# A change to a kernel

A Trainium2 kernel in raw Bass. Each change is traced through the code before it is run; then its result is given, and at the end why.

## The inputs

The reference program's inputs, by name, type and shape:

~~~text
x: float32 [4, 512, 1024]
ctx_4096: float32 [4, 64, 1024]
mask_BxS2_ik0: int32 [4, 64]
L0_xattn_lora_B: float32 [8, 1024, 64]
L0_xattn_router_W: float32 [8, 1024]
L0_xattn_router_b: float32 [8]
L1_xattn_Wq: float32 [1024, 1024]
L1_xattn_bq: float32 [1024]
L1_xattn_Wk: float32 [1024, 1024]
L1_xattn_bk: float32 [1024]
L1_xattn_Wv: float32 [1024, 1024]
L1_xattn_bv: float32 [1024]
L1_xattn_Wo: float32 [1024, 1024]
L1_xattn_bo: float32 [1024]
L1_xattn_ln_g: float32 [1024]
L1_xattn_ln_b: float32 [1024]
~~~

## The kernel

This version passes the check below. Parts that the changes do not touch are left out, as marked.

~~~python
from contextlib import ExitStack
import concourse.bass as bass
from concourse import mybir
F32 = mybir.dt.float32
F32R = mybir.dt.float32r
I32 = mybir.dt.int32
U8 = mybir.dt.uint8
ALU = mybir.AluOpType
ACT = mybir.ActivationFunctionType
AX_X = mybir.AxisListType.X
P = 128
NB = 4
TOK = 512
H = 1024
KC = H // P
U = 256
UB = TOK // U
TU = U // P
CB = UB * KC
NH = 32
HD = H // NH
HPC = P // HD
V = 64
R = 64
NR = 8
RC = NR * R // P
LOG = R + NR
SCALE = float(HD) ** -0.5
LORA_SCALE = 32.0 / R
FAR = 3.0e38
# ... lines 31 to 36 stand in the diff
    if not isinstance(value, int) or value > 0:
        eng.wait_ge(sem, value)
def xattn_kernel(nc, xT, ctxT, mask, BT, rWT, rb, WqT, bq, WkT, bk, WvT, bv, WoT, bo, ln_g, ln_b, out):
    x_v = xT.rearrange("b (k p) t -> b p k t", p=P)
    w_v = {n: w.rearrange("(k p) n -> p k n", p=P) for n, w in
           (("q", WqT), ("k", WkT), ("v", WvT), ("o", WoT), ("B", BT))}
# ... lines 43 to 48 stand in the diff
    with ExitStack() as ctx:
        def sb(name, shape, dt=F32, stack=ctx):
            return stack.enter_context(nc.sbuf_tensor(name, shape, dt))
        def sem(name):
            return ctx.enter_context(nc.semaphore(name))
        ident = sb("ident", [P, P])
        bq_c = sb("bq_c", [P, KC])
        bk_c = sb("bk_c", [P, KC])
        bv_c = sb("bv_c", [P, KC])
        eps_c = sb("eps_c", [P, 1])
        mask_i = sb("mask_i", [P, NB * V], I32)
# ... lines 60 to 75 stand in the diff
        kbd_hi = sb("kbd_hi", [P, KC, HPC * V], F32R)
        kbd_lo = sb("kbd_lo", [P, KC, HPC * V], F32R)
        vbd_hi = sb("vbd_hi", [P, KC, 2, P], F32R)
        vbd_lo = sb("vbd_lo", [P, KC, 2, P], F32R)
        region3 = ExitStack()
        x_sb = [sb(f"x_sb{u}", [P, KC, U], F32, region3) for u in range(2)]
        u_hi = sb("u_hi", [P, RC, U], F32R, region3)
        u_lo = sb("u_lo", [P, RC, U], F32R, region3)
        t_sb = [sb(f"t_sb{k}", [P, U], F32, region3) for k in range(2)]
        pos = [sb(f"pos{k}", [P, U], F32, region3) for k in range(2)]
        neg = [sb(f"neg{k}", [P, U], F32, region3) for k in range(2)]
        finite = [sb(f"finite{k}", [P, U], U8, region3) for k in range(2)]
        region3.close()
        region3 = ExitStack()
        s_sb = [sb(f"s_sb{k}", [P, TU * HPC, V], F32, region3) for k in range(4)]
        p_hi = [sb(f"p_hi{k}", [P, 2, U], F32R, region3) for k in range(2)]
        p_lo = [sb(f"p_lo{k}", [P, 2, U], F32R, region3) for k in range(2)]
        q_hi = [sb(f"q_hi{k}", [P, U], F32R, region3) for k in range(4)]
        q_lo = [sb(f"q_lo{k}", [P, U], F32R, region3) for k in range(4)]
        q_raw = [sb(f"q_raw{k}", [P, 2, U], F32, region3) for k in range(2)]
# ... lines 96 to 102 stand in the diff
        a_rhs = sb("a_rhs", [P, KC, LOG], F32, region4)
        hn_sb = [sb(f"hn_sb{k}", [P, TU, 2 * P], F32, region4) for k in range(2)]
        q_sb = [sb(f"q_sb{k}", [P, 2, U], F32, region4) for k in range(2)]
        bo_b = sb("bo_b", [P, H], F32, region4)
        rb_b = sb("rb_b", [P, NR], F32, region4)
        a_sb = sb("a_sb", [P, TU, R], F32, region4)
        lg = sb("lg", [P, TU, NR], F32, region4)
        lg_max = sb("lg_max", [P, TU], F32, region4)
        lg_sum = sb("lg_sum", [P, TU], F32, region4)
# ... lines 112 to 124 stand in the diff
        mask_b = sb("mask_b", [P, V])
        stats = sb("stats", [P, 2, 6])
# ... lines 127 to 132 left out
        ps = ctx.enter_context(nc.psum_tensor("ps", [P, 8, 512], F32))
        ps_al = ps[:, 0, 0:TU * LOG].rearrange("p (t n) -> p t n", t=TU)
        ps_u = [ps[:, 1, :], ps[:, 2, :]]
        ps_up = [ps[:, 3, 0:U], ps[:, 4, 0:U]]
        ps_hn = [ps[:, 5, 0:U], ps[:, 2, 0:U]]
        ps_q = [ps[:, 6, 0:U], ps[:, 7, 0:U]]
        ps_kv = [ps[:, 6, :], ps[:, 7, :]]
        ps_s = [ps[:, 0, :], ps[:, 1, :]]
        ps_t = [ps[:, 2, :].rearrange("p (g n) -> p g n", g=2), ps[:, 3, :].rearrange("p (g n) -> p g n", g=2)]
# ... lines 142 to 149 stand in the diff
        mask_step, a_step = sem("mask_step"), sem("a_step")
        k_mm, k_out, v_mm, v_out = sem("k_mm"), sem("k_out"), sem("v_mm"), sem("v_out")
        al_mm, route, route_exp = sem("al_mm"), sem("route"), sem("route_exp")
        u_ready, ut_mm, uhi_done, ulo_done = sem("u_ready"), sem("ut_mm"), sem("uhi_done"), sem("ulo_done")
        up_mm, t_ready, f_ready = sem("up_mm"), sem("t_ready"), sem("f_ready")
        sign_step, sign_ready, h_ready = sem("sign_step"), sem("sign_ready"), sem("h_ready")
        hhi_done, hlo_done = sem("hhi_done"), sem("hlo_done")
        hn_mm, hn_copied = sem("hn_mm"), sem("hn_copied")
# ... lines 158 to 164 stand in the diff
        qhi_done, qlo_done = sem("qhi_done"), sem("qlo_done")
        s_mm, s_scaled, min_done = sem("s_mm"), sem("s_scaled"), sem("min_done")
        exp_done, inv_done, p_ready = sem("exp_done"), sem("inv_done"), sem("p_ready")
        sub_done, sum_done = sem("sub_done"), sem("sum_done")
        pt_mm, phi_done, plo_done = sem("pt_mm"), sem("phi_done"), sem("plo_done")
        pv_mm, chi_done, clo_done = sem("pv_mm"), sem("chi_done"), sem("clo_done")
        o_mm, z_ready, bn_done, ag_done = sem("o_mm"), sem("z_ready"), sem("bn_done"), sem("ag_done")
# ... lines 172 to 178 stand in the diff
        def phase_a_over(eng):
            for k in range(2):
                eng.wait_ge(q_stored[k], 16 * ALL // 4)
# ... lines 182 to 192 stand in the diff
                    else:
                        stages[what](i, p)
        def run_phase_a(eng, stages):
            for p in range(UB):
                run_unit_a(0, p, stages)
            with eng.Fori(1, NB) as i:
                for p in range(UB):
                    run_unit_a(i, p, stages)
            run_unit_a(NB - 1, UB, stages)
        def run_phase_b(eng, step):
# ... lines 203 to 205 left out
            with eng.Fori(2, NB) as i:
                for m in range(CB):
# ... lines 208 to 214 stand in the diff
        block = ctx.enter_context(nc.Block())
# ... lines 216 to 236 stand in the diff
            def store_h(i, p, g):
                wait(sp, hn_copied, i * CB + KC * p + 2 * g + 2)
                sp.dma_start(hn_pairs[i, p, g], hn_sb[g % 2][:]).then_inc(hn_stored[g % 2], 16)
            def store_q(i, p, g):
# ... lines 241 to 283 stand in the diff
                sp.dma_start(q_raw[g % 2][:].rearrange("p a n -> p (a n)"), q_d[i, p, g]).then_inc(q_in[g % 2], 16)
            def load_res(i, n):
                wait(sp, out_stored[n % 4], 16 * (i + n // 4))
                sp.dma_start(z_sb[n % 4][:], hn_tiles[4 * i + n]).then_inc(res_in[n % 4], 16)
# ... lines 288 to 303 stand in the diff
                        (load_res if load else store_out)(i, n)
            run_phase_b(sp, step)
            for k in range(4):
                sp.wait_ge(out_stored[k], 16 * NB)
        @block.tensor
        def _(pe):
            def three(dst, pairs, first=True, last=True):
                n = len(pairs)
                for j, (lh, ll, rh, rl) in enumerate(pairs):
                    pe.matmul(dst, lh, rh, start=(first and j == 0), stop=False)
                    pe.matmul(dst, lh, rl, start=False, stop=False)
                    mm = pe.matmul(dst, ll, rh, start=False, stop=(last and j == n - 1))
                return mm
            def a_and_logits(i, p):
                wait(pe, x_in[p], 16 * (i + 1))
                wait(pe, route, 7 * (UB * i + p))
                for t in range(TU):
                    for k in range(KC):
                        mm = pe.matmul(ps_al[:, t, :], x_sb[p][:, k, t * P:(t + 1) * P], a_rhs[:, k, :],
                                       start=(k == 0), stop=(k == KC - 1))
                mm.then_inc(al_mm, 1)
            def u_transposed(i, p):
                for t in range(TU):
                    n = TU * p + t
                    wait(pe, u_ready, TU * UB * i + n + 1)
                    wait(pe, ulo_done, TU * UB * i + n - 1)
                    wait(pe, hn_copied, i * CB + KC * p)
                    for j in range(RC):
                        mm = pe.transpose(ps_u[t][:, j * P:(j + 1) * P],
                                          u_sb[t][:].rearrange("p n r -> p (n r)")[:, j * P:(j + 1) * P], ident[:])
                    mm.then_inc(ut_mm, 1)
            def h_rows(i, m):
                wait(pe, h_ready, i * CB + m + 1)
                wait(pe, hn_copied, i * CB + m - 1)
                for t in range(TU):
                    mm = pe.transpose(ps_hn[m % 2][:, t * P:(t + 1) * P], h_t[m % 4][:, t * P:(t + 1) * P], ident[:])
                mm.then_inc(hn_mm, 1)
            def update(i, m):
                c = m % KC
                wait(pe, ulo_done, TU * UB * i + TU * (m // KC + 1))
                wait(pe, t_ready, i * CB + m - 1)
                cols = slice(c * P, (c + 1) * P)
                three(ps_up[c % 2], [(b_hi[:, j, cols], b_lo[:, j, cols], u_hi[:, j, :], u_lo[:, j, :])
                                     for j in range(RC)]).then_inc(up_mm, 1)
# ... lines 348 to 352 left out
            def query(i, m):
                c, u = m % KC, (m // KC) % UB
                wait(pe, hlo_done, i * CB + KC * (m // KC + 1))
                wait(pe, q_copied, i * CB + m - 1)
                cols = slice(c * P, (c + 1) * P)
# ... lines 358 to 364 stand in the diff
            def expand(i, p):
                u_transposed(i, p)
                if isinstance(i, int) and i == 0:
                    pe.wait_ge(stage_lo, RC)
# ... lines 369 to 399 stand in the diff
                wait(pe, klo_done, 8 * i + 8 * (m // CB) + (8 if c >= 4 else 4))
                wait(pe, s_scaled, i * CB + m - 1)
                for t in range(TU):
                    rows = slice(t * P, (t + 1) * P)
                    mm = three(ps_s[c % 2][:, t * 256:(t + 1) * 256],
                               [(q_hi[c % 4][:, rows], q_lo[c % 4][:, rows], kbd_hi[:, c, :], kbd_lo[:, c, :])])
                mm.then_inc(s_mm, 1)
            def p_transposed(i, m):
# ... lines 408 to 410 left out
                for g in range(2):
                    for t in range(TU):
                        mm = pe.transpose(ps_t[c % 2][:, g, t * P:(t + 1) * P],
                                          s_sb[c % 4][:, HPC * t + 2 * g:HPC * t + 2 * g + 2, :].rearrange("p h v -> p (h v)"),
                                          ident[:])
                mm.then_inc(pt_mm, 1)
# ... lines 417 to 423 left out
            def projection(i, n, part):
                u, t, half = (n // 4) % UB, (n % 4) // 2, n % 2
# ... lines 426 to 429 left out
                rows, cols = slice(t * P, (t + 1) * P), slice(half * 512, (half + 1) * 512)
                mm = three(ps_o[n % 2], [(act_hi[u][:, k, rows], act_lo[u][:, k, rows], w_hi[:, k, cols], w_lo[:, k, cols])
                                         for k in range(4 * part, 4 * part + 4)], first=(part == 0), last=(part == 1))
                if part == 1:
                    mm.then_inc(o_mm, 1)
            def step(i, m):
# ... lines 436 to 439 left out
                group, part = output_group(m)
                if live(i, group, 8):
                    if isinstance(i, int) and i == 0 and group == 0 and part == 0:
                        pe.wait_ge(stage_lo, RC + 2 * KC)
                    projection(i, group, part)
                if live(i, m - 6, CB):
# ... lines 446 to 448 left out
        def _(dve):
            dve.wait_ge(ctx_in, 16)
            for n in range(3):
                if n >= 1:
                    dve.wait_ge(a_step, n)
                dve.tensor_tensor(a_rhs[:, :, 0:R], ctx_t[:, :, 0:R] if n == 0 else a_rhs[:, :, 0:R],
                                  ctx_t[:, :, (n + 1) * R:(n + 2) * R], ALU.add).then_inc(a_step, 1)
            def split_low(n):
                dst = b_lo[:, n, :] if n < RC else w_lo[:, (n - RC) % KC, :]
                src = b_hi[:, n, :] if n < RC else w_hi[:, (n - RC) % KC, :]
                dve.wait_ge(stage_hi, n + 1)
                dve.tensor_tensor(dst, stage[n % 4][:], src, ALU.subtract).then_inc(stage_lo, 1)
            def mask_addend():
                flat = mask_f[:].rearrange("p b v -> p (b v)")
                dve.wait_ge(small_in, 112)
                dve.tensor_scalar(flat, mask_i[:], 0.0, None, ALU.not_equal).then_inc(mask_step, 1)
                dve.wait_ge(mask_step, 1)
                dve.tensor_reduce(n_set[:], mask_f[:], AX_X, ALU.add).then_inc(mask_step, 1)
                dve.wait_ge(mask_step, 2)
                dve.reciprocal(n_inv[:], n_set[:]).then_inc(mask_step, 1)
# ... lines 469 to 472 left out
                dve.tensor_tensor(mask_f[:], mask_f[:], n_set[:].unsqueeze(2).to_broadcast([P, NB, V]), ALU.add).then_inc(mask_step, 1)
            def router(i, p):
                done = 7 * (UB * i + p)
                bc = [P, TU, NR]
                wait(dve, al_mm, UB * i + p + 1)
                wait(dve, u_ready, TU * (UB * i + p))
                dve.tensor_tensor(lg[:], ps_al[:, :, R:LOG], rb_b[:].unsqueeze(1).to_broadcast(bc), ALU.add).then_inc(route, 1)
                dve.tensor_copy(a_sb[:], ps_al[:, :, 0:R]).then_inc(route, 1)
                wait(dve, route, done + 2)
                dve.tensor_reduce(lg_max[:], lg[:], AX_X, ALU.max).then_inc(route, 1)
                wait(dve, route, done + 3)
                dve.tensor_tensor(lg[:], lg[:], lg_max[:].unsqueeze(2).to_broadcast(bc), ALU.subtract).then_inc(route, 1)
                wait(dve, route_exp, UB * i + p + 1)
                dve.tensor_reduce(lg_sum[:], lg[:], AX_X, ALU.add).then_inc(route, 1)
                wait(dve, route, done + 5)
                dve.reciprocal(lg_inv[:], lg_sum[:]).then_inc(route, 1)
                wait(dve, route, done + 6)
                dve.tensor_tensor(w_sb[:], lg[:], lg_inv[:].unsqueeze(2).to_broadcast(bc), ALU.mult).then_inc(route, 1)
# ... lines 491 to 493 left out
            def u_low(i, p):
                for t in range(TU):
                    wait(dve, uhi_done, TU * (UB * i + p) + t + 1)
# ... lines 497 to 501 left out
            def add_x(i, m):
                c, u = m % KC, m // KC
                wait(dve, up_mm, i * CB + m + 1)
                wait(dve, sign_ready, i * CB + m - 1)
                wait(dve, h_ready, i * CB + m - 1)
# ... lines 507 to 512 left out
            def keep_finite(i, m):
# ... lines 514 to 516 left out
                dve.copy_predicated(h_t[m % 4][:], finite[m % 2][:], t_sb[m % 2][:]).then_inc(h_ready, 1)
            def h_low(i, m):
                wait(dve, hhi_done, i * CB + m + 1)
                dve.tensor_tensor(act_lo[m // KC][:, m % KC, :], h_t[m % 4][:], act_hi[m // KC][:, m % KC, :],
                                  ALU.subtract).then_inc(hlo_done, 1)
            def copy_h_rows(i, m):
# ... lines 523 to 525 left out
                dve.tensor_tensor(hn_sb[c // 2 % 2][:, :, P * (c % 2):P * (c % 2) + P],
                                  ps_hn[c % 2].rearrange("p (t n) -> p t n", t=TU),
                                  bo_b[:, c * P:(c + 1) * P].unsqueeze(1).to_broadcast([P, TU, P]), ALU.add).then_inc(hn_copied, 1)
            def update(i, m):
# ... lines 530 to 532 left out
                    h_low(i, m - 2)
                if c >= 1:
# ... lines 535 to 542 stand in the diff
                keep_finite(i, m)
                copy_h_rows(i, m - 2)
                h_low(i, m)
# ... lines 546 to 564 stand in the diff
                for j in range(HPC):
                    rows, cols = slice(HD * j, HD * j + HD), slice(V * j, V * j + V)
                    dve.tensor_tensor(kbd_lo[rows, cs, cols], k_b[rows, cs, :], kbd_hi[rows, cs, cols],
                                      ALU.subtract).then_inc(klo_done, 1)
            def v_low(i, half):
                cs = slice(4 * half, 4 * half + 4)
                wait(dve, vhi_done, 8 * i + 4 * half + 4)
                for s in range(2):
                    for g in range(2):
                        rows, cols = slice(64 * s, 64 * s + 64), slice(64 * g + HD * s, 64 * g + HD * s + HD)
                        dve.tensor_tensor(vbd_lo[rows, cs, g, cols], v_b[rows, cs, g, :], vbd_hi[rows, cs, g, cols],
# ... lines 576 to 579 left out
            def scale_and_min(i, m):
# ... lines 581 to 584 left out
                dve.scalar_tensor_tensor(s_sb[c % 4][:], ps_s[c % 2].rearrange("p (h v) -> p h v", v=V), -SCALE,
# ... lines 586 to 605 left out
            def residual(i, n):
                t, half = n // 2, n % 2
# ... lines 608 to 610 left out
                dve.tensor_tensor(z, ps_o[half], z, ALU.add).then_inc(z_ready, 1)
# ... lines 612 to 614 left out
                dve.bn_stats(stats[:, half, :], z).then_inc(bn_done, 1)
# ... lines 616 to 631 left out
            def step(i, m):
                p, c = m // KC, m % KC
                if live(i, m - 2, CB):
                    scale_and_min(i, m - 2)
                if live(i, m - 3, CB):
                    inverse(i, m - 3)
                if live(i, m - 7, CB):
                    ctx_low(i, m - 7)
                if live(i, m - 5, CB):
                    p_low(i, m - 5)
                if m == 1:
                    set_mask(i)
# ... lines 644 to 649 stand in the diff
                                      (6, moments, 2 * (p - 2) + 1), (7, newton, 2 * (p - 2) + 1)):
                    if c == at and live(i, n, 4):
# ... lines 652 to 654 left out
        def _(act):
            act.preload_act_table_set("natural_log_exp_and_others")
            def split_high(n):
                dst = b_hi[:, n, :] if n < RC else w_hi[:, (n - RC) % KC, :]
                act.wait_ge(stage_in[n % 4], 16 * (n // 4 + 1))
                act.activation(dst, stage[n % 4][:], ACT.Copy).then_inc(stage_hi, 1)
            def router_exp(i, p):
                wait(act, route, 7 * (UB * i + p) + 4)
                act.activation(lg[:], lg[:], ACT.Exp).then_inc(route_exp, 1)
                if isinstance(i, int) and i == 0 and p == 0:
                    for n in range(RC):
                        split_high(n)
            def u_high(i, p):
                wait(act, up_mm, i * CB + KC * p)
                for t in range(TU):
                    wait(act, ut_mm, TU * (UB * i + p) + t + 1)
                    act.activation(u_hi[:, :, t * P:(t + 1) * P], ps_u[t].rearrange("p (j n) -> p j n", j=RC),
                                   ACT.Copy).then_inc(uhi_done, 1)
            def h_high(i, m):
                wait(act, h_ready, i * CB + m + 1)
                wait(act, q_mm, i * CB + KC * (m // KC - 1))
                act.activation(act_hi[m // KC][:, m % KC, :], h_t[m % 4][:], ACT.Copy).then_inc(hhi_done, 1)
            def copy_q(i, m):
                c = m % KC
                wait(act, q_mm, i * CB + m + 1)
                wait(act, q_stored[c // 2 % 2], i * 64 + 32 * (m // KC) + 16 * (c // 4))
                act.activation(q_sb[c // 2 % 2][:, c % 2, :], ps_q[c % 2], ACT.Identity, bias=bq_c[:, c:c + 1]).then_inc(q_copied, 1)
# ... lines 682 to 711 stand in the diff
                        rows, cols = slice(64 * s, 64 * s + 64), slice(64 * g + HD * s, 64 * g + HD * s + HD)
                        act.activation(vbd_hi[rows, cs, g, cols], v_b[rows, cs, g, :], ACT.Copy).then_inc(vhi_done, 1)
# ... lines 714 to 718 left out
            def exponential(i, m):
                wait(act, min_done, i * CB + m + 1)
                wait(act, inv_done, i * CB + m - 1)
                for h in range(ACT_HEADS):
                    act.activation(s_sb[m % 4][:, h, :], s_sb[m % 4][:, h, :], ACT.Exp, bias=s_min[m % 2][:, h:h + 1],
                                   scale=-1.0, accum_out=s_sum[m % 2][:, h:h + 1]).then_inc(exp_done, 1)
                rest = s_sb[m % 4][:, ACT_HEADS:, :]
                wait(act, sub_done, i * CB + m + 1)
                act.activation(rest, rest, ACT.Exp, scale=-1.0).then_inc(exp_done, 1)
# ... lines 728 to 731 left out
            def ctx_high(i, m):
                c, u = m % KC, (m // KC) % UB
# ... lines 734 to 736 left out
                act.activation(act_hi[u][:, c, :], ps_v[c % 2], ACT.Identity, bias=bv_c[:, c:c + 1]).then_inc(chi_done, 1)
            def inverse_deviation(i, n):
                wait(act, ag_done, 4 * i + n + 1)
                act.activation(log_var[:], mv[:, 1:2], ACT.Ln, bias=eps_c[:, 0:1]).then_inc(log_done, 1)
# ... lines 741 to 743 left out
            def normalise(i, n):
                z = z_sb[n % 4]
                wait(act, offset_done, 4 * i + n + 1)
                act.activation(z[:], z[:], ACT.Identity, bias=offset[:, 0:1], scale=rstd[:, 0:1]).then_inc(norm_done, 1)
            def step(i, m):
                p, c = m // KC, m % KC
                if live(i, m, CB):
                    q_high(i, m)
                if live(i, m - 7, CB):
# ... lines 753 to 763 stand in the diff
                        stage_(i, n)
            run_phase_b(act, step)
        @block.gpsimd
        def _(pool):
# ... lines 768 to 772 left out
            def expand(i, p):
                for t in range(TU):
                    wait(pool, route, 7 * (UB * i + p) + 7)
                    wait(pool, ut_mm, TU * (UB * i + p) + t - 1)
                    pool.tensor_tensor(u_sb[t][:], a_sb[:, t, :].unsqueeze(1).to_broadcast([P, NR, R]),
                                       w_sb[:, t, :].unsqueeze(2).to_broadcast([P, NR, R]), ALU.mult).then_inc(u_ready, 1)
            def signs(i, m):
                wait(pool, sign_step, 2 * (i * CB + m) + 2)
                wait(pool, hn_mm, i * CB + m - 3)
                wait(pool, hlo_done, i * CB + m - 3)
# ... lines 783 to 795 stand in the diff
                                   ALU.subtract).then_inc(qlo_done, 1)
            def normalise_p(i, m):
                wait(pool, inv_done, i * CB + m + 1)
                pool.tensor_tensor(s_sb[m % 4][:], s_sb[m % 4][:],
                                   s_inv[m % 2][:].unsqueeze(2).to_broadcast([P, TU * HPC, V]), ALU.mult).then_inc(p_ready, 1)
            def subtract_min(i, m):
                rest = s_sb[m % 4][:, ACT_HEADS:, :]
                wait(pool, min_done, i * CB + m + 1)
                pool.tensor_tensor(rest, rest, s_min[m % 2][:, ACT_HEADS:].unsqueeze(2).to_broadcast(
# ... lines 805 to 810 stand in the diff
                cols = slice(half * 512, (half + 1) * 512)
                wait(pool, gain_done, 8 * i + 2 * n + half + 1)
                pool.tensor_tensor(z_sb[n % 4][:, cols], z_sb[n % 4][:, cols], lb_b[:, cols], ALU.add).then_inc(out_ready, 1)
            def step(i, m):
                p, c = m // KC, m % KC
                if live(i, m, CB):
                    q_low(i, m)
                if live(i, m - 2, CB):
                    subtract_min(i, m - 2)
                if live(i, m - 3, CB):
                    normalise_p(i, m - 3)
                for at, stage_, n, half in (
# ... lines 823 to 826 left out
                    if c == at and live(i, n, 4):
                        stage_(i, n, half)
# ... lines 829 to 857 left out
~~~

## The check

Each version is built for the chip and then run in the instruction-level simulator with its race detector on. The run must end, and the outputs must be finite and agree with the reference within bounds. A version can fail by a data race, a semaphore race, a deadlock, NaN or inf, wrong values, a read of memory that it has not written, or a refusal by the build. The simulator fills memory that was never written with NaN and refuses most reads of bytes that still belong to an earlier tile.

## Change 1, to the kernel above

~~~diff
--- before.py
+++ after.py
@@ -31,6 +31,8 @@
 ACT_HEADS = 4
 EXPS = ACT_HEADS + 1
 EPS = 1e-5
+REGION_3 = max(2 * KC * U + 2 * RC * U + 6 * U + 2 * U // 4, 4 * TU * HPC * V + 8 * U + 8 * U + 4 * U + 2 * KC * V)
+REGION_4 = max(4 * U + 2 * NR * R + KC * LOG + 8 * P * TU + H + NR + TU * (R + 2 * NR + 3) + 64, 2 * H)
 def live(i, n, per):
     return n < per and (not isinstance(i, int) or i * per + n >= 0)
 def wait(eng, sem, value):
@@ -43,6 +45,10 @@
     ctx_v = ctxT.rearrange("(k p) v -> p k v", p=P)
     hn_d = nc.dram_tensor("h_rows", (NB, UB, U, H), F32, kind="Internal").ap()
     q_d = nc.dram_tensor("q_cols", (NB, UB, KC // 2, P, 2 * U), F32, kind="Internal").ap()
+    k_d = nc.dram_tensor("keys", (NB, P, KC, V), F32, kind="Internal").ap()
+    v_d = nc.dram_tensor("values", (NB * V, H), F32, kind="Internal").ap()
+    k_chunks = k_d.rearrange("b p c v -> c p b v")
+    v_heads = v_d.rearrange("(b v) (c s d) -> b s v c d", v=V, s=2, d=HD)
     hn_pairs = hn_d.rearrange("b u (t p) (g n) -> b u g p t n", p=P, n=2 * P)
     hn_tiles = hn_d.rearrange("b u (t p) n -> (b u t) p n", p=P)
     out_v = out.rearrange("b (t p) n -> (b t) p n", p=P)
@@ -60,16 +66,22 @@
         mask_f = sb("mask_f", [P, NB, V])
         n_set = sb("n_set", [P, NB])
         n_inv = sb("n_inv", [P, NB])
+        act_hi = [sb("act_hi0", [P, KC, U], F32R)]
+        act_lo = [sb("act_lo0", [P, KC, U], F32R)]
         with ExitStack() as s:
             ctx_t = sb("ctx_t", [P, KC, NB * V], F32, s)
-        act_hi, act_lo = [], []
-        for u in range(2):
-            act_hi.append(sb(f"act_hi{u}", [P, KC, U], F32R))
-            act_lo.append(sb(f"act_lo{u}", [P, KC, U], F32R))
+        act_hi.append(sb("act_hi1", [P, KC, U], F32R))
+        act_lo.append(sb("act_lo1", [P, KC, U], F32R))
+        HK = KC // 2
+        wk_raw, wv_raw = [], []
+        with ExitStack() as s:
+            wk_raw.append(sb("wk_raw0", [P, HK, H], F32, s))
+            wv_raw.append(sb("wv_raw0", [P, HK, H], F32, s))
         w_hi = sb("w_hi", [P, KC, H], F32R)
+        with ExitStack() as s:
+            wk_raw.append(sb("wk_raw1", [P, HK, H], F32, s))
+            wv_raw.append(sb("wv_raw1", [P, HK, H], F32, s))
         w_lo = sb("w_lo", [P, KC, H], F32R)
-        with ExitStack() as s:
-            wk_raw = sb("wk_raw", [P, KC, H], F32, s)
         with ExitStack() as s:
             b_hi = sb("b_hi", [P, RC, H], F32R, s)
             b_lo = sb("b_lo", [P, RC, H], F32R, s)
@@ -96,7 +108,7 @@
         k_b = sb("k_b", [P, KC, V], F32, region3)
         v_b = sb("v_b", [P, KC, 2, HD], F32, region3)
         region3.close()
-        wv_raw = sb("wv_raw", [P, KC, H])
+        sb("region3", [P, REGION_3], F32)
         region4 = ExitStack()
         h_t = [sb(f"h_t{k}", [P, U], F32, region4) for k in range(4)]
         u_sb = [sb(f"u_sb{k}", [P, NR, R], F32, region4) for k in range(2)]
@@ -112,13 +124,15 @@
         lg_inv = sb("lg_inv", [P, TU], F32, region4)
         w_sb = sb("w_sb", [P, TU, NR], F32, region4)
         region4.close()
-        k_all = sb("k_all", [P, NB + 1, KC, V])
-        v_all = sb("v_all", [P, NB + 1, KC * 2, HD])
-        g_b = sb("g_b", [P, H])
-        lb_b = sb("lb_b", [P, H])
+        with ExitStack() as s:
+            g_b = sb("g_b", [P, H], F32, s)
+            lb_b = sb("lb_b", [P, H], F32, s)
+        sb("region4", [P, REGION_4], F32)
         with ExitStack() as s:
             stage = [sb(f"stage{k}", [P, H], F32, s) for k in range(4)]
         z_sb = [sb(f"z_sb{k}", [P, H]) for k in range(4)]
+        k_sb = [sb(f"k_sb{k}", [P, NB * V]) for k in range(2)]
+        v_sb = sb("v_sb", [P, H // 2])
         s_min = [sb(f"s_min{k}", [P, TU * HPC]) for k in range(2)]
         s_sum = [sb(f"s_sum{k}", [P, TU * HPC]) for k in range(2)]
         s_inv = [sb(f"s_inv{k}", [P, TU * HPC]) for k in range(2)]
@@ -142,8 +156,9 @@
         ps_v = [ps[:, 4, 0:U], ps[:, 5, 0:U]]
         ps_o = [ps[:, 6, :], ps[:, 7, :]]
         ident_set, ident_ready = sem("ident_set"), sem("ident_ready")
-        small_in, ctx_in, ctx_again = sem("small_in"), sem("ctx_in"), sem("ctx_again")
-        wk_in, wv_in = sem("wk_in"), sem("wv_in")
+        small_in, ctx_in, router_in = sem("small_in"), sem("ctx_in"), sem("router_in")
+        wk_in, wv_in = [sem(f"wk_in{k}") for k in range(2)], [sem(f"wv_in{k}") for k in range(2)]
+        k_stored, v_stored = [sem(f"k_stored{k}") for k in range(2)], sem("v_stored")
         stage_in = [sem(f"stage_in{k}") for k in range(4)]
         stage_hi, stage_lo = sem("stage_hi"), sem("stage_lo")
         x_in = [sem(f"x_in{u}") for u in range(2)]
@@ -158,7 +173,7 @@
         hn_stored = [sem(f"hn_stored{k}") for k in range(2)]
         q_mm, q_copied = sem("q_mm"), sem("q_copied")
         q_stored = [sem(f"q_stored{k}") for k in range(2)]
-        gain_in, zeroed, kv_in = sem("gain_in"), sem("zeroed"), sem("kv_in")
+        gain_in, zeroed, k_in, v_in = sem("gain_in"), sem("zeroed"), sem("k_in"), sem("v_in")
         khi_done, klo_done, vhi_done, vlo_done = sem("khi_done"), sem("klo_done"), sem("vhi_done"), sem("vlo_done")
         mask_set = sem("mask_set")
         q_in = [sem(f"q_in{k}") for k in range(2)]
@@ -172,7 +187,6 @@
         log_done, guess_done, nudge_done = sem("log_done"), sem("guess_done"), sem("nudge_done")
         rstd_done, offset_done, norm_done = sem("rstd_done"), sem("offset_done"), sem("norm_done")
         gain_done, out_ready = sem("gain_done"), sem("out_ready")
-        spare_set = sem("spare_set")
         res_in = [sem(f"res_in{k}") for k in range(4)]
         out_stored = [sem(f"out_stored{k}") for k in range(4)]
         ALL = NB * CB
@@ -182,11 +196,15 @@
                 eng.wait_ge(hn_stored[k], 16 * ALL // 4)
         UNIT_A = ["route", "q0", "q1", "expand", "q2", "u0", "u1", "q3", "u2", "q4", "u3", "u4", "q5", "u5",
                   "q6", "u6", "u7", "flush", "q7", "rows"]
+        KEYS_VALUES = ((0, 1), (2,), (3,), (4, 5), (6,), (7,), (8,), (9, 10, 11))
         def run_unit_a(i, p, stages):
             for what in UNIT_A:
                 if what[0] == "q":
                     if live(i, p - 1, UB):
                         stages["query"](i, KC * (p - 1) + int(what[1]))
+                    else:
+                        for group in KEYS_VALUES[int(what[1])]:
+                            stages["project"](group)
                 elif live(i, p, UB):
                     if what[0] == "u":
                         stages["update"](i, KC * p + int(what[1]))
@@ -208,7 +226,7 @@
                     step(i, m)
             for m in range(CB, 2 * CB + 6):
                 step(NB - 1, m)
-        PLACE = (("k", 0, 0), ("k", 2, 1), ("v", 3, 0), ("v", 6, 1))
+        PLACE = (("k", 1, 0), ("k", 2, 1), ("v", 3, 0), ("v", 6, 1))
         def output_group(m):
             p, c = m // KC, m % KC
             return (4 * (p - 1), c % 2) if c >= 6 else (4 * (p - 2) + 1 + c // 2, c % 2)
@@ -216,21 +234,33 @@
         @block.sync
         def _(sp):
             sp.dma_start(ctx_t[:], ctx_v).then_inc(ctx_in, 16)
-            sp.dma_start(a_rhs[:, :, R:LOG], rWT.rearrange("(k p) n -> p k n", p=P)).then_inc(small_in, 16)
+            sp.dma_start(a_rhs[:, :, R:LOG], rWT.rearrange("(k p) n -> p k n", p=P)).then_inc(router_in, 16)
+            sp.dma_start(rb_b[:], rb.unsqueeze(0).to_broadcast([P, NR])).then_inc(router_in, 16)
             sp.dma_start(x_sb[0][:], x_v[0, :, :, 0:U]).then_inc(x_in[0], 16)
-            sp.dma_start(rb_b[:], rb.unsqueeze(0).to_broadcast([P, NR])).then_inc(small_in, 16)
-            for n in range(RC):
-                sp.dma_start(stage[n][:], w_v["B"][:, n, :]).then_inc(stage_in[n], 16)
             for dst, src in ((bq_c, bq), (bk_c, bk), (bv_c, bv)):
                 sp.dma_start(dst[:], src).then_inc(small_in, 16)
             sp.dma_start(mask_i[:], mask.rearrange("b v -> (b v)").unsqueeze(0).to_broadcast([P, NB * V])).then_inc(small_in, 16)
+            for k in range(2):
+                sp.dma_start(wk_raw[k][:], w_v["k"][:, HK * k:HK * (k + 1), :]).then_inc(wk_in[k], 16)
+            for n in range(RC):
+                sp.dma_start(stage[n][:], w_v["B"][:, n, :]).then_inc(stage_in[n], 16)
             sp.dma_start(bo_b[:], bo.unsqueeze(0).to_broadcast([P, H])).then_inc(small_in, 16)
+            for k in range(2):
+                sp.dma_start(wv_raw[k][:], w_v["v"][:, HK * k:HK * (k + 1), :]).then_inc(wv_in[k], 16)
             sp.dma_start(x_sb[1][:], x_v[0, :, :, U:2 * U]).then_inc(x_in[1], 16)
             def load_weight(n, src):
                 sp.wait_ge(stage_lo, n - 3)
                 sp.dma_start(stage[n % 4][:], src).then_inc(stage_in[n % 4], 16)
-            for k in range(KC):
+            for k in range(4):
                 load_weight(RC + k, w_v["q"][:, k, :])
+            def store_group(n):
+                if n < KC:
+                    sp.wait_ge(k_out, n + 1)
+                    sp.dma_start(k_chunks[n], k_sb[n % 2][:].rearrange("p (b v) -> p b v", b=NB)).then_inc(k_stored[n % 2], 16)
+                else:
+                    t, half = (n - KC) // 2, n % 2
+                    sp.wait_ge(v_out, n - KC + 1)
+                    sp.dma_start(v_d[t * P:(t + 1) * P, half * (H // 2):(half + 1) * (H // 2)], v_sb[:]).then_inc(v_stored, 16)
             def load_x(i, p):
                 wait(sp, t_ready, i * CB + KC * (p + 1))
                 sp.dma_start(x_sb[p][:], x_v[i + 1, :, :, p * U:(p + 1) * U]).then_inc(x_in[p], 16)
@@ -241,43 +271,47 @@
                 wait(sp, q_copied, i * CB + KC * p + 2 * g + 2)
                 dst = q_d[i, p, g] if p >= 0 else q_d[i - 1, UB - 1, g]
                 sp.dma_start(dst, q_sb[g % 2][:].rearrange("p a n -> p (a n)")).then_inc(q_stored[g % 2], 16)
-            def batch_a(i, last):
-                for p in range(UB):
-                    q = live(i, p - 1, UB)
-                    for g in range(KC // 2):
-                        if q:
-                            store_q(i, p - 1, g)
-                        if g >= 1:
-                            store_h(i, p, g - 1)
-                    store_h(i, p, 3)
-                    if not last:
-                        load_x(i, p)
-            batch_a(0, False)
-            with sp.Fori(1, NB - 1) as i:
-                batch_a(i, False)
-            batch_a(NB - 1, True)
-            sp.wait_ge(up_mm, ALL)
-            sp.dma_start(wk_raw[:], w_v["k"]).then_inc(wk_in, 16)
-            sp.wait_ge(q_mm, ALL - KC)
-            sp.dma_start(ctx_t[:], ctx_v).then_inc(ctx_again, 16)
-            sp.wait_ge(h_ready, ALL)
-            sp.dma_start(wv_raw[:], w_v["v"]).then_inc(wv_in, 16)
+            def unit_a(i, p, last):
+                for g in range(KC // 2):
+                    store_q(i, p - 1, g)
+                    if g >= 1:
+                        store_h(i, p, g - 1)
+                store_h(i, p, 3)
+                if not last:
+                    load_x(i, p)
+            for n in range(7):
+                store_group(n)
+            store_h(0, 0, 0)
+            store_group(7)
+            for k in range(4, KC):
+                load_weight(RC + k, w_v["q"][:, k, :])
+            store_group(8)
+            store_h(0, 0, 1)
+            store_h(0, 0, 2)
+            for n in range(9, KC + 4):
+                store_group(n)
+            store_h(0, 0, 3)
+            load_x(0, 0)
+            unit_a(0, 1, False)
             for k in range(4):
                 load_weight(RC + KC + k, w_v["o"][:, k, :])
+            with sp.Fori(1, NB - 1) as i:
+                for p in range(UB):
+                    unit_a(i, p, False)
+            for p in range(UB):
+                unit_a(NB - 1, p, True)
             for g in range(KC // 2):
                 store_q(NB - 1, UB - 1, g)
-            for k in range(4, KC):
-                load_weight(RC + KC + k, w_v["o"][:, k, :])
             phase_a_over(sp)
-            sp.dma_start(g_b[:], ln_g.unsqueeze(0).to_broadcast([P, H])).then_inc(gain_in, 16)
-            sp.dma_start(lb_b[:], ln_b.unsqueeze(0).to_broadcast([P, H])).then_inc(gain_in, 16)
-            sp.wait_ge(v_mm, 4)
-            sp.wait_ge(k_out, KC)
+            for k in range(2):
+                sp.wait_ge(k_stored[k], 16 * KC // 2)
+            sp.wait_ge(v_stored, 16 * 4)
             def load_kv(i):
                 wait(sp, klo_done, 8 * i)
                 wait(sp, vlo_done, 8 * i)
-                sp.dma_start(k_b[:], k_all[:, i, :, :]).then_inc(kv_in, 16)
-                sp.dma_start(v_b[:].rearrange("p c s d -> p (c s) d"), v_all[:, i, :, :]).then_inc(kv_in, 16)
+                sp.dma_start(k_b[:], k_d[i]).then_inc(k_in, 16)
+                for s in range(2):
+                    sp.dma_start(v_b[64 * s:64 * s + 64, :, :, :].rearrange("p c g d -> p (c g) d"), v_heads[i, s]).then_inc(v_in, 16)
             def load_q(i, m):
                 p, g = m // KC, (m % KC) // 2
                 wait(sp, qlo_done, i * CB + m - 2)
@@ -288,16 +322,20 @@
             def store_out(i, n):
                 wait(sp, out_ready, 8 * i + 2 * n + 2)
                 sp.dma_start(out_v[4 * i + n], z_sb[n % 4][:]).then_inc(out_stored[n % 4], 16)
-            sp.wait_ge(stage_lo, RC + 2 * KC)
-            sp.wait_ge(v_out, 16)
-            sp.wait_ge(spare_set, 2)
-            load_kv(0)
             def step(i, m):
                 p, c = m // KC, m % KC
                 if c % 2 == 0 and live(i, m, CB):
                     load_q(i, m)
-                if m == 8:
-                    load_kv(i + 1)
+                if m == 0:
+                    load_kv(i)
+                if isinstance(i, int) and i == 0:
+                    if m in (2, 3):
+                        for k in range(2 * m, 2 * m + 2):
+                            load_weight(RC + KC + k, w_v["o"][:, k, :])
+                    if m == 5:
+                        sp.dma_start(g_b[:], ln_g.unsqueeze(0).to_broadcast([P, H])).then_inc(gain_in, 16)
+                        sp.dma_start(lb_b[:], ln_b.unsqueeze(0).to_broadcast([P, H])).then_inc(gain_in, 16)
+                        sp.wait_ge(stage_lo, RC + 2 * KC)
                 for at, load, n in ((4, True, 2 * (p - 1)), (0, True, 2 * (p - 2) + 1),
                                     (1, False, 2 * (p - 3)), (5, False, 2 * (p - 3) + 1)):
                     if c == at and live(i, n, 4):
@@ -358,7 +396,7 @@
                 three(ps_q[c % 2], [(w_hi[:, k, cols], w_lo[:, k, cols], act_hi[u][:, k, :], act_lo[u][:, k, :])
                                     for k in range(KC)]).then_inc(q_mm, 1)
             pe.wait_ge(a_step, 3)
-            pe.wait_ge(small_in, 112)
+            pe.wait_ge(router_in, 32)
             pe.wait_ge(ident_ready, 1)
             def route_once(i, p):
                 a_and_logits(i, p)
@@ -369,31 +407,33 @@
             def query_in_turn(i, m):
                 if isinstance(i, int) and i == 0 and m == 0:
                     pe.wait_ge(stage_lo, RC + KC)
+                    pe.wait_ge(v_out, 4)
                 query(i, m)
-            run_phase_a(pe, {"route": route_once, "expand": expand, "update": update, "query": query_in_turn,
+            def project(n):
+                if n < KC:
+                    if n >= 2:
+                        pe.wait_ge(k_out, n - 1)
+                    for k in range(KC):
+                        if n == 0 and k % HK == 0:
+                            pe.wait_ge(wk_in[k // HK], 16)
+                        mm = pe.matmul(ps_kv[n % 2][:, 0:NB * V], wk_raw[k // HK][:, k % HK, n * P:(n + 1) * P],
+                                       ctx_t[:, k, :], start=(k == 0), stop=(k == KC - 1))
+                    mm.then_inc(k_mm, 1)
+                else:
+                    t, half = (n - KC) // 2, n % 2
+                    if n < KC + 2:
+                        pe.wait_ge(k_out, n - 1)
+                    else:
+                        pe.wait_ge(v_out, n - KC - 1)
+                    for k in range(KC):
+                        if n == KC and k % HK == 0:
+                            pe.wait_ge(wv_in[k // HK], 16)
+                        mm = pe.matmul(ps_kv[n % 2], ctx_t[:, k, t * P:(t + 1) * P],
+                                       wv_raw[k // HK][:, k % HK, half * (H // 2):(half + 1) * (H // 2)],
+                                       start=(k == 0), stop=(k == KC - 1))
+                    mm.then_inc(v_mm, 1)
+            run_phase_a(pe, {"project": project, "route": route_once, "expand": expand, "update": update, "query": query_in_turn,
                              "flush": lambda i, p: None, "rows": last_h_rows})
-            pe.wait_ge(ctx_again, 16)
-            pe.wait_ge(wk_in, 16)
-            for c in range(KC):
-                if c < 2:
-                    pe.wait_ge(q_copied, ALL)
-                else:
-                    pe.wait_ge(k_out, c - 1)
-                for k in range(KC):
-                    mm = pe.matmul(ps_kv[c % 2][:, 0:NB * V], wk_raw[:, k, c * P:(c + 1) * P], ctx_t[:, k, :],
-                                   start=(k == 0), stop=(k == KC - 1))
-                mm.then_inc(k_mm, 1)
-            pe.wait_ge(wv_in, 16)
-            for n in range(4):
-                t, half = n // 2, n % 2
-                pe.wait_ge(k_out, KC - 1 + n % 2)
-                if n >= 2:
-                    pe.wait_ge(v_out, 4 * (n - 1))
-                for k in range(KC):
-                    mm = pe.matmul(ps_kv[n % 2], ctx_t[:, k, t * P:(t + 1) * P], wv_raw[:, k, half * 512:(half + 1) * 512],
-                                   start=(k == 0), stop=(k == KC - 1))
-                mm.then_inc(v_mm, 1)
-            pe.wait_ge(v_out, 16)
             def scores(i, m):
                 c = m % KC
                 wait(pe, qlo_done, i * CB + m + 1)
@@ -535,8 +575,6 @@
                     keep_finite(i, m - 1)
                 if c >= 3:
                     copy_h_rows(i, m - 3)
-                if isinstance(i, int) and i == 0 and m < KC:
-                    split_low(RC + m)
             def flush(i, p):
                 m = KC * p + KC - 1
                 h_low(i, m - 1)
@@ -546,19 +584,22 @@
             def last_h_rows(i, p):
                 copy_h_rows(i, KC * p + 6)
                 copy_h_rows(i, KC * p + 7)
-            run_phase_a(dve, {"route": router, "expand": u_low, "update": update, "query": lambda i, m: None,
+                if isinstance(i, int) and i == 0 and p == 0:
+                    for k in range(HK, KC):
+                        split_low(RC + k)
+            def copy_values(n):
+                if n == KC:
+                    for k in range(HK):
+                        split_low(RC + k)
+                if n >= KC:
+                    dve.wait_ge(v_mm, n - KC + 1)
+                    if n > KC:
+                        dve.wait_ge(v_stored, 16 * (n - KC))
+                    dve.tensor_copy(v_sb[:], ps_kv[n % 2]).then_inc(v_out, 1)
+            dve.wait_ge(router_in, 32)
+            run_phase_a(dve, {"project": copy_values, "route": router, "expand": u_low, "update": update, "query": lambda i, m: None,
                               "flush": flush, "rows": last_h_rows})
-            for n in range(KC):
-                split_low(RC + KC + n)
             phase_a_over(dve)
-            for n in range(4):
-                t, half = n // 2, n % 2
-                dve.wait_ge(v_mm, n + 1)
-                for b in (2 * t, 2 * t + 1):
-                    src = ps_kv[n % 2][64 * (b % 2):64 * (b % 2) + 64, :].rearrange("p (c s d) -> p c s d", s=2, d=HD)
-                    for s in range(2):
-                        dve.tensor_copy(v_all[64 * s:64 * s + 64, b, half * 8:half * 8 + 8, :],
-                                        src[:, :, s, :]).then_inc(v_out, 1)
             def k_low(i, half):
                 cs = slice(4 * half, 4 * half + 4)
                 wait(dve, khi_done, 8 * i + 4 * half + 4)
@@ -644,6 +685,9 @@
                 for place, at, half in PLACE:
                     if m == at:
                         (k_low if place == "k" else v_low)(i, half)
+                if isinstance(i, int) and i == 0 and m < 4:
+                    for k in range(2 * m, 2 * m + 2):
+                        split_low(RC + KC + k)
                 if c % 2 == 0 and live(i, 4 * (p - 2) + c // 2, 8):
                     residual(i, 4 * (p - 2) + c // 2)
                 for at, stage_, n in ((2, moments, 2 * (p - 2)), (3, newton, 2 * (p - 2)),
@@ -682,30 +726,40 @@
             def update(i, m):
                 if m % KC >= 1:
                     h_high(i, m - 1)
-                if isinstance(i, int) and i == 0 and m < KC:
-                    split_high(RC + m)
             def flush(i, p):
                 h_high(i, KC * p + KC - 1)
-            act.wait_ge(small_in, 112)
-            run_phase_a(act, {"route": router_exp, "expand": u_high, "update": update, "query": copy_q, "flush": flush,
-                              "rows": lambda i, p: None})
+            def copy_keys(n):
+                if n < KC:
+                    if n == 0:
+                        act.wait_ge(small_in, 80)
+                    act.wait_ge(k_mm, n + 1)
+                    if n >= 2:
+                        act.wait_ge(k_stored[n % 2], 16 * (n // 2))
+                    act.activation(k_sb[n % 2][:], ps_kv[n % 2][:, 0:NB * V], ACT.Identity, bias=bk_c[:, n:n + 1]).then_inc(k_out, 1)
+                if n == KC:
+                    act.wait_ge(k_mm, KC)
+                    for k in range(HK):
+                        split_high(RC + k)
+            def rest_of_wq(i, p):
+                if isinstance(i, int) and i == 0 and p == 0:
+                    act.wait_ge(v_mm, 4)
+                    for k in range(HK, KC):
+                        split_high(RC + k)
+            run_phase_a(act, {"project": copy_keys, "route": router_exp, "expand": u_high, "update": update, "query": copy_q, "flush": flush,
+                              "rows": rest_of_wq})
             act.wait_ge(q_mm, ALL)
             phase_a_over(act)
-            for c in range(KC):
-                split_high(RC + KC + c)
-                act.wait_ge(k_mm, c + 1)
-                act.activation(k_all[:, 0:NB, c, :], ps_kv[c % 2][:, 0:NB * V].rearrange("p (b v) -> p b v", b=NB),
-                               ACT.Identity, bias=bk_c[:, c:c + 1]).then_inc(k_out, 1)
             act.wait_ge(zeroed, 4)
             def k_high(i, half):
                 cs = slice(4 * half, 4 * half + 4)
-                wait(act, kv_in, 32 * i + 32)
+                wait(act, k_in, 16 * i + 16)
                 wait(act, s_mm, i * CB - 4 + 4 * half)
                 for j in range(HPC):
                     rows, cols = slice(HD * j, HD * j + HD), slice(V * j, V * j + V)
                     act.activation(kbd_hi[rows, cs, cols], k_b[rows, cs, :], ACT.Copy).then_inc(khi_done, 1)
             def v_high(i, half):
                 cs = slice(4 * half, 4 * half + 4)
+                wait(act, v_in, 32 * i + 32)
                 wait(act, pv_mm, i * CB - 4 + 4 * half)
                 for s in range(2):
                     for g in range(2):
@@ -753,11 +807,14 @@
                     ctx_high(i, m - 7)
                 if live(i, m - 5, CB):
                     p_high(i, m - 5)
-                if live(i, m - 2, CB):
-                    exponential(i, m - 2)
                 for place, at, half in PLACE:
                     if m == at:
                         (k_high if place == "k" else v_high)(i, half)
+                if live(i, m - 2, CB):
+                    exponential(i, m - 2)
+                if isinstance(i, int) and i == 0 and m < 4:
+                    for k in range(2 * m, 2 * m + 2):
+                        split_high(RC + KC + k)
                 for at, stage_, n in ((2, inverse_deviation, 2 * (p - 2)), (4, normalise, 2 * (p - 2)),
                                       (6, inverse_deviation, 2 * (p - 2) + 1), (0, normalise, 2 * (p - 3) + 1)):
                     if c == at and live(i, n, 4):
@@ -783,13 +840,10 @@
                 pool.tensor_tensor(h_t[m % 4][:], pos[m % 2][:], neg[m % 2][:], ALU.add).then_inc(sign_ready, 1)
             run_phase_a(pool, {"route": lambda i, p: None, "expand": expand, "update": signs,
                                "query": lambda i, m: None, "flush": lambda i, p: None,
-                               "rows": lambda i, p: None})
-            pool.wait_ge(k_mm, KC)
+                               "rows": lambda i, p: None, "project": lambda n: None})
+            pool.wait_ge(up_mm, ALL)
             for z in (kbd_hi, kbd_lo, vbd_hi, vbd_lo):
                 pool.memset(z[:].bitcast(F32), 0.0).then_inc(zeroed, 1)
-            pool.wait_ge(gain_in, 32)
-            for z in (k_all, v_all):
-                pool.memset(z[:, NB, :, :], 0.0).then_inc(spare_set, 1)
             def q_low(i, m):
                 wait(pool, qhi_done, i * CB + m + 1)
                 pool.tensor_tensor(q_lo[m % 4][:], q_raw[m % KC // 2 % 2][:, m % 2, :], q_hi[m % 4][:],
@@ -805,6 +859,8 @@
                     [P, TU * HPC - ACT_HEADS, V]), ALU.subtract).then_inc(sub_done, 1)
             def gain(i, n, half):
                 cols = slice(half * 512, (half + 1) * 512)
+                if isinstance(i, int) and 4 * i + n == 0 and half == 0:
+                    pool.wait_ge(gain_in, 32)
                 wait(pool, norm_done, 4 * i + n + 1)
                 pool.tensor_tensor(z_sb[n % 4][:, cols], z_sb[n % 4][:, cols], g_b[:, cols], ALU.mult).then_inc(gain_done, 1)
             def shift(i, n, half):
~~~

### Trace

1. The hunks, in order.
 - Constants `REGION_3` and `REGION_4` are added.
 - DRAM scratch `k_d` and `v_d` is added, with views `k_chunks` and `v_heads`.
 - `ctx_t` moves under `act_hi[1]`. `wk_raw` and `wv_raw` become halves under `w_hi` and `w_lo`.
 - Placeholder `region3` replaces `wv_raw`.
 - `k_all` and `v_all` go, `g_b`/`lb_b` move under region 4, and `k_sb` and `v_sb` are new.
 - Semaphores: `router_in`, `wk_in[2]`, `wv_in[2]`, `k_stored[2]`, `v_stored`, `k_in` and `v_in` come in. `ctx_again`, `kv_in` and `spare_set` go.
 - `KEYS_VALUES` runs groups 0 to 11 in the query places of the first unit. `PLACE` moves one k entry from 0 to 1.
 - SP: start-up loads are reordered and split over `router_in` and `small_in`. `store_group`, `unit_a` and a new `load_kv` appear, and the Wo loads move partly into phase B.
 - PE: `router_in` wait, `project`, a `v_out` wait; the old K/V loops go.
 - DVE: `copy_values`, moved `split_low` calls, a `router_in` wait.
 - ACT: `copy_keys`, `rest_of_wq`, `k_in`/`v_in` waits, moved `split_high` calls.
 - Pool: `up_mm` wait before the memsets, `gain_in` wait moved into `gain`.

2. Region sizes. Phase A of region 3 in floats: 4096 + 2048 + 1536 + 128 = 7808. Phase B: 2048 + 2048 + 2048 + 1024 + 1024 = 8192. The maximum, 8192 floats (32 KiB), equals the removed `wv_raw`. `REGION_4` is 1024 + 1024 + 576 + 2048 + 1024 + 8 + 166 + 64 = 5934 floats, which covers its tensors. The removed `k_all`, `v_all`, `g_b` and `lb_b` were 7168 floats, and `k_sb` plus `v_sb` add 1024, so the footprint shrinks slightly. No space fault.

3. Does `ctx_t` (8 KiB) clash with `act_hi[1]` (8 KiB at the same address)? `act_hi[1]` is first written by `h_high(0, 8)` in unit 1. Before it, ACT passes `rest_of_wq(0, 0)` with `act.wait_ge(v_mm, 4)`, so all readers of `ctx_t` are done. That wait closes it.

4. Do the raw weights clash with `w_hi`/`w_lo`? `wk_raw[0]` lies on `w_hi` rows 0 to 3, `wv_raw[0]` on rows 4 to 7, and the second halves lie likewise on `w_lo`. Rows 0 to 3 are split after `act.wait_ge(k_mm, KC)`, rows 4 to 7 after `act.wait_ge(v_mm, 4)`. DVE's `split_low` follows through `stage_hi`. Closed.

5. PSUM banks 6 and 7. `project(n)` uses bank 6 + n%2. Group 2 waits `k_out` 1, group 8 waits `k_out` 7, group 9 waits `k_out` 8, group 10 waits `v_out` 1. The first query writes bank 6 after `pe.wait_ge(v_out, 4)`. Every bank is evacuated before reuse.

6. Start-up counts. `router_in` receives two DMAs, 32, and both PE and DVE wait 32. `small_in` now receives `bq_c`, `bk_c`, `bv_c`, `mask_i` and `bo_b`: 5 × 16 = 80. ACT's `act.wait_ge(small_in, 80)` matches. Before the change it received seven DMAs, 112. Who else waits on `small_in`? The unchanged `mask_addend` on DVE still has `dve.wait_ge(small_in, 112)`. Its lines lie between the hunks that end at old line 399 and begin at old line 535, so no hunk edits it.

7. Can 112 still be reached? `small_in` is incremented only in the printed start-up lines of SP, by 16 each, once per run: 16, 32, 48, 64, 80. `a_rhs` and `rb_b`, the missing 32, now go to `router_in`. The old total of 112 was made by exactly the seven printed DMAs, which leaves no sign of an eighth increment elsewhere. The semaphore stops at 80.

8. Is `mask_addend` called? The call itself falls in lines left out. But the printed body is what fills `mask_f` (`dve.tensor_scalar(flat, mask_i[:], ...)`) and ends with the final addend, and it raises `mask_step`. `set_mask(i)` in phase B is the evident consumer. The passing version needs it to apply the mask, so it must run on DVE, whose program goes in order. DVE therefore stops at that wait for ever. PE, ACT and Pool then wait for DVE increments such as `ulo_done`, `h_ready` or `v_out`, and SP for their stores. Whichever place the call has, DVE never finishes.

9. Remaining places: phase A order on SP. `store_h(0, 0, 0)` needs `hn_copied` 2, made by DVE in u3 and u4, before group 7 in q5. `load_weight(RC + 7)` needs `stage_lo` 8, made by `copy_values(8)`, which does not depend on SP's later stores. `store_h(0, 0, 2)` needs `hn_copied` 6; u7 gives 5 and the flush gives 6, before DVE waits `v_stored` 32 at group 10. No cycle there.

10. K/V round trip. `k_chunks[n]` is [128, 4, 64], matching `k_sb` rearranged. `v_heads[i, s]` is [64, 16, 32], matching `v_b` from partition 64s with (c g) = 16. Partitions come only from dim 0, as the Trainium skill requires of an SBUF-side DMA pattern. The reads follow `k_stored` 64 per slot (four stores each) and `v_stored` 64, both full counts, so the data has landed. Slot reuse of `k_sb` waits 16 × (n // 2), correct.

11. Stage buffers in phase B. Wo rows 0 to 3 load at `stage_lo` 9 to 12. Steps 0 and 1 split 12 to 15; SP at m = 2 and 3 waits 13 to 16 and loads 16 to 19; `stage_lo` ends at 20. The wait at m = 5 precedes the first `load_res` at m = 12 onto the same bytes. `g_b` and `lb_b` cover `h_t` and `u_sb`, and are loaded after `phase_a_over(sp)`. Pool's memsets follow `up_mm` at ALL, the last read of `b_hi`/`b_lo`. All close.

12. Weighing. The placement, the new overlays, the banks and the DRAM round trip hold. One fault remains and it does not depend on timing: the `small_in` total fell from 112 to 80 while `mask_addend` still asks for 112. The only unseen link is the place of the call, and masking in the passing code requires one. No build rule or earlier race was found ahead of it. The forecast is a hang with DVE stuck on `small_in`.

Verdict before the run: it deadlocks (chance of passing: 4 in 100).

### Result

The version deadlocked.

~~~text
DeadlockException: Deadlock detected!
simulate(): machine quiescent with 57 timeline(s) still parked — deadlock:
  core 0 I-4163: parked on SemWait { wait: SyncWait { sync_type: semaphore, id: 102, ant_name: Some("small_in"), wait_mode: sem_ge_imm, wait_value: Some(112), wait_reg: None }, receive_overhead_ns: 7 }
  core 0 I-6196: parked on SemWait { wait: SyncWait { sync_type: semaphore, id: 138, ant_name: Some("h_ready"), wait_mode: sem_ge_imm, wait_value: Some(1), wait_reg: None }, receive_overhead_ns: 8 }
[cut]
~~~

## Trying a fix

Step 7 of the trace already found this: `small_in` stops at 80. In the first printed parked line, I-4163 waits for 112 on it, which is the wait in `mask_addend`. The second line, `h_ready` 1, is a follower. The list is cut. The wait must ask for the new full total.

~~~diff
--- before.py
+++ after.py
@@ -501,5 +501,5 @@
             def mask_addend():
                 flat = mask_f[:].rearrange("p b v -> p (b v)")
-                dve.wait_ge(small_in, 112)
+                dve.wait_ge(small_in, 80)
                 dve.tensor_scalar(flat, mask_i[:], 0.0, None, ALU.not_equal).then_inc(mask_step, 1)
                 dve.wait_ge(mask_step, 1)
~~~

Five DMAs add 16 each, so 80 is both reachable and the full total: `mask_i` and `bo_b` have landed when DVE passes. `a_rhs` and `rb_b` stay covered by `router_in` 32 on PE and DVE. No space or order changes. The risk is a second fault that the hang hid, most likely in the K/V stores, the overlays or the early phase B steps. The printed counts there close, so a pass is likely. Chance of passing: 88 in 100.

The patched version passed the check.

The pass confirms that 80 is reachable and that no second fault shows in the simulator; the patched version was not run on a chip. The patch cures the fault: 80 is the full total on `small_in`, so `mask_i` and `bo_b` have landed. It adds no order and gives up no part of the change. DVE still waits for `bo_b` before the mask work, as it did before.

## Why change 1 failed

The deciding rule is arithmetic in the code: a wait for more than everything ever added to its semaphore never ends. Before the change the loads of `a_rhs` and `rb_b` counted on `small_in` too, and made up the total that `mask_addend` asks for. A chip would hang too (not run), since no other printed line raises `small_in`.

The trace in hindsight. Steps 6 to 8 decided it, and they hold.

Step 8 inferred the left-out call of `mask_addend` from the need for a mask; the parked wait settles that it runs. Step 7 took the printed loads as all the increments, and the message and the pass at 80 fit that.

The trace named no second fault, and the patched version showed none. Its pass supports the closures of steps 2 to 5 and 9 to 11 in the simulator only, and tests none of those hunks alone.

To carry over. When a change removes some of a semaphore's increments or moves them to another semaphore, add up what remains and compare it with every wait on the old one, including waits in functions that the diff does not touch.
